# A change to a kernel

A Trainium2 kernel in raw Bass for eight cores. Each change is traced through the code before it is run; then its result is given, and at the end why.

## The inputs

From the reference program:

~~~python
kernel_name = 'mk_seq_preln_d2_jaxref_1024_bb2b7e'
~~~

The reference program's inputs, by name, type and shape, before any split over the cores:

~~~text
L0_attn_x: float32 [8, 2048, 1024]
L0_attn_Wz: float32 [1024, 1024]
L0_attn_bz: float32 [1024]
L0_attn_Wh: float32 [1024, 1024]
L0_attn_bh: float32 [1024]
L0_attn_gamma: float32 [1024]
L0_attn_beta: float32 [1024]
L0_ffn_W_fc: float32 [4096, 1024]
L0_ffn_b_fc: float32 [4096]
L0_ffn_A_fc: float32 [16, 1024]
L0_ffn_B_fc: float32 [4096, 16]
L0_ffn_W_proj: float32 [1024, 4096]
L0_ffn_b_proj: float32 [1024]
L0_ffn_A_proj: float32 [16, 4096]
L0_ffn_B_proj: float32 [1024, 16]
L1_attn_time_decay: float32 [1024]
L1_attn_time_first: float32 [1024]
L1_attn_time_mix_k: float32 [1, 1, 1024]
L1_attn_time_mix_v: float32 [1, 1, 1024]
L1_attn_time_mix_r: float32 [1, 1, 1024]
L1_attn_Wk: float32 [1024, 1024]
L1_attn_Wv: float32 [1024, 1024]
L1_attn_Wr: float32 [1024, 1024]
L1_attn_Wo: float32 [1024, 1024]
L1_ffn_weight: float32 [1024, 1024]
L1_ffn_aux_weight1: float32 [1024, 1024]
L1_ffn_aux_weight2: float32 [1024, 1024]
L1_ffn_bias: float32 [1024]
~~~

## The kernel

This version passes the check below. Parts that the changes do not touch are left out, as marked.

~~~python
import numpy as np
import concourse.bass as bass
import concourse.mybir as mybir
from concourse.bass_utils import run_bass_kernel_spmd
F32 = mybir.dt.float32
BF16 = mybir.dt.bfloat16
AF = mybir.ActivationFunctionType
OP = mybir.AluOpType
AX = mybir.AxisListType
P = 128
D = 1024
KT = 8
N = 512
NT = 4
T = N * NT
LN_EPS = 1e-5
MAGIC = 12582912.0
R_LOW = 40.0
KB = 1024
STEPS = 14
LNEXP = "natural_log_exp_and_others"
SIGM = "sigmoid_and_others"
GELU = "gelu_and_others"
NO = (0,) * STEPS
HALF = (slice(0, 4), slice(4, 8))
LN1_AT = {0: {1: range(0, 4), 2: range(4, 8)}, 1: {3: range(0, 4), 4: range(4, 8)}, 2: {5: range(0, 4), 6: range(4, 8)}}
ROW1_AT = {0: 3, 1: 5, 2: 7}
NORM1_AT = {0: {4: (0,), 5: (1,), 6: (2,), 7: (3,)}, 1: {6: (0,), 7: (1,), 8: (2,), 9: (3,)}, 2: {8: (0, 1), 9: (2,), 10: (3,)}}
HS_LATE = {6: range(0, 4), 7: range(4, 7)}
# ... lines 30 to 36 stand in the diff
FFCAP = {1: (0,) * 12 + (2, 2), 2: (1,) * 8 + (3,) * 6, 3: (1, 2) * 4 + (3,) * 6}
POST_Q, POST_F = 2, 3
FC_IN_L = (("fc", 24), ("fc", 25))
WO_AHEAD, WO_IN_F = 6, (0, 1, 2, 6, 7)
def group(i):
    hf, r = divmod(i, 24)
    if r < 16:
        return "fc", hf, 16 * hf + r, 8 * hf + r // 4
    return "pr", hf, r - 16, 8 * hf + 4 + (r - 16) // 2
def plan():
    quant, ff, n, i, step = {}, {}, 0, 0, 0
    while n < 64 or i < 48:
        t, s = divmod(step, STEPS) if step < NT * STEPS else (NT, step - NT * STEPS)
        q = QUANT.get(t, NO)[s] if t < NT else POST_Q
        f = FFCAP.get(t, NO)[s] if t < NT else POST_F
        before = i
        quant[t, s], ff[t, s] = [], []
        while q and n < 64 and (n < 12 or before > max(k for k in range(48) if group(k)[3] == n // 4 - 3)):
            quant[t, s].append(n)
            n, q = n + 1, q - 1
        have = n if t == NT else n - len(quant[t, s])
        while f and i < 48 and 4 * group(i)[3] + 3 < have and (i % 24 < 16 or before >= i - i % 24 + 16):
            ff[t, s].append(i)
            i, f = i + 1, f - 1
        step += 1
    return quant, ff, max(s for t, s in ff if t == NT) + 1
def max_of(c):
    w, r = divmod(c, 32)
    return (r // 16) * 8 + 4 * w + (r % 16) // 4, r % 4
def quant_buf(n):
    return n % 2 if n < Q_EARLY else (n - Q_EARLY) % 4
# ... lines 68 to 81 left out
    def at(self, *key):
        return self.sem, (self.known[key] if self.known is not None else self.by)
# ... lines 84 to 89 left out
    def wait_ge(self, sem, val):
        if self.met.get(sem.name, 0) < val:
            self.e.wait_ge(sem, val)
            self.met[sem.name] = val
class Ring:
    def __init__(self, banks):
        self.free = [(b, None) for b in banks]
        self.bank = {}
    def take(self, *key):
        b, before = self.free.pop(0)
        self.bank[key] = b
        return b, before
    def give(self, *key):
        self.free.append((self.bank[key], key))
def program(nc, known):
# ... lines 105 to 126 left out
    def at(name, off, shape, dt):
        return nc.alloc_sbuf_tensor_at(name, shape, dt, offset=base + off)
# ... lines 129 to 185 left out
    tw, vw, sw, gw, yw = Gate(te), Gate(ve), Gate(se), Gate(ge), Gate(sy)
# ... lines 187 to 206 left out
    RED, MXALL, QSC = ev("reduced"), ev("max_all"), ev("scale")
    G_, U_, SC = ev("gate_g"), ev("gate_u"), ev("scan_h")
# ... lines 209 to 211 left out
    XSUB, XH = ev("x1_sub"), ev("x1_hat")
# ... lines 213 to 236 left out
    L, F = Ring((0, 1, 2, 3)), Ring((6, 7))
    emptied = {"z": GC, "h": G_, "comp": CE, "lora": QW, "scale": QSC, "fc": HMD, "pr": X2,
               "k": EKD, "v": KVM, "r": ERL, "wo": X3, "last": YO, "mean": ROWA, "sq": VAR}
    quant_at, ff_at, post = plan()
# ... lines 241 to 252 left out
    def ring_of(kind, *key):
        if kind in ("comp", "lora") or kind in ("fc", "pr") and key[0] > 0 and (kind, key[1]) not in FC_IN_L:
            return F
        if kind in ("k", "v", "r") and key == (NT - 1, 0) or kind == "wo" and key[0] == NT - 1 and key[1] in WO_IN_F:
            return F
        return L
# ... lines 259 to 261 left out
    def pe():
        sq = [0, 3]
        turn = [None]
        lora_ring = [F]
        next_tile = []
        def bank(ring, kind, *key):
            b, before = ring.take(kind, *key)
            if before is not None:
                tw.wait_ge(*emptied[before[0]].at(*before[1:]))
            return ps(b)
        def stat(kind, t, kk, vector_sq=False):
            i = sq[0] % sq[1]
            sq[0] += 1
            if kk == 0:
                tw.wait_ge(*CONST.at())
                if kind in ("l3", "l4"):
                    bank(L, "mean", kind, t)
                    bank(L, "sq", kind, t)
                elif (kind, t) != PAIR_ORDER[0]:
                    bk, bt = PAIR_ORDER[PAIR_ORDER.index((kind, t)) - 1]
                    if bk == "h":
                        tw.wait_ge(*HMUL.at(bt, KT - 1))
                    elif bk == "x":
                        tw.wait_ge(*XH.at(bt, 1))
                    elif bt == 0:
                        tw.wait_ge(*XH.at("ln1", 1))
                    else:
                        tw.wait_ge(*ROWA.at("l", bt))
                        tw.wait_ge(*VAR.at("l", bt))
            bs, bq = stat_banks(kind, t)
            tw.wait_ge(*SQ.at(kind, t, kk))
            if vector_sq:
                tw.wait_ge(*SQV.at(kind, t, kk))
            te.matmul(bs, ONES[:], SQC[i][:], start=(kk == 0), stop=(kk == KT - 1))
            te.matmul(bq, ONES[:], SQQ[i][:], start=(kk == 0), stop=(kk == KT - 1)).then_inc(PST.mark(kind, t, kk), 1)
            if kind in ("l3", "l4") and kk == KT - 1:
                L.give("mean", kind, t)
                L.give("sq", kind, t)
        def gate(t, m):
            ms = slice(m % 4 * P, (m % 4 + 1) * P)
            tw.wait_ge(*WZD[m // 4].at())
            b = bank(L, "z", t, m)
            for kk in range(KT):
                if t == 0:
                    tw.wait_ge(*XH.at("ln1", kk // 4))
                else:
                    tw.wait_ge(*XN1.at(t, kk // 2))
                ins = te.matmul(b, WZb[:, m // 4, kk, ms], XB[t % 2][:, kk, :], start=(kk == 0), stop=(kk == KT - 1))
            ins.then_inc(PZ.mark(t, m), 1)
            tw.wait_ge(*WHD[m // 4].at())
            b = bank(L, "h", t, m)
            for kk in range(KT):
                ins = te.matmul(b, WHb[:, m // 4, kk, ms], XB[t % 2][:, kk, :], start=(kk == 0), stop=(kk == KT - 1))
            ins.then_inc(PH.mark(t, m), 1)
            L.give("z", t, m)
            if t == 0 or m > 0:
                L.give("h", t, m)
        def comp(i):
            r, h = (i % 16) // 2, i % 2
            hs = slice(h * N, (h + 1) * N)
            if i < 16:
                tw.wait_ge(*A1D.at())
                tw.wait_ge(*A2D.at())
                lw, rw, c = A1b, A2b, r
            else:
                tw.wait_ge(*W1D[r // 4].at())
                tw.wait_ge(*CE.at(14 + h))
                lw, rw, c = W1b[r // 4], PPb, r % 4
            b = bank(F, "comp", i)
# ... lines 331 to 333 left out
            F.give("comp", i)
        def scale(w):
            tw.wait_ge(*MXC.at(w))
            b = bank(L, "scale", w)
            te.matmul(b[:, 0:1], ONE1[:], MX[0:1, 33:34], start=True, stop=True).then_inc(PSC.mark(w), 1)
            L.give("scale", w)
        def lora(n):
            j, u = divmod(n, 4)
            hf, i = divmod(j, 8)
            if i < 4:
                c = 4 * hf + i
                tw.wait_ge(*LSC.at("fc"))
# ... lines 346 to 352 left out
            else:
                tw.wait_ge(*LSC.at("pr"))
# ... lines 355 to 365 left out
        def ffn_w(g):
            tw.wait_ge(*(QW.at(4 * g + 3, 1) if g < 16 else FPD[g % 3].at(g)))
            return FP[g % 3]
        def fc(t, f):
# ... lines 370 to 372 left out
            tw.wait_ge(*(XH.at(0, 1) if t == 0 else XFD.at(t)))
# ... lines 374 to 381 left out
            if f == 31 and t + 1 < NT:
                stream[turn[0]].append(("xf", t + 1))
        def pr(t, hf, m):
# ... lines 385 to 387 left out
            ring = L if t == 0 else F
            b = bank(ring, "pr", t, hf, m)
            for kk in range(16):
                tw.wait_ge(*HMD.at(t, 16 * hf + kk))
# ... lines 392 to 396 left out
        def give_back(g):
            if 16 <= g + 3 < 16 * NT:
                stream[turn[0]].append(("fp", g + 3))
        def l1_w(n):
            tw.wait_ge(*(LWC if n < 10 else LWD)[n % 3].at(n))
            return LW[n % 3]
        def l1_give(n):
            if 10 <= n + 3 < 12 * NT:
                (stream[turn[0]] if (n + 3) % 12 >= 3 or turn[0] == NT else next_tile).append(("l1", n + 3))
        def kvr(v, m):
            n = 12 * v + m
            w = l1_w(n)[:, 0:3 * D].rearrange("p (k c) -> p k c", k=KT)
            tw.wait_ge(*MIX.at(v, KT - 1, 2))
            for j, (done, kind) in enumerate(((PK, "k"), (PV, "v"), (PR_, "r"))):
                b = bank(L, kind, v, m)
# ... lines 412 to 414 left out
            for kind in "krv":
                L.give(kind, v, m)
            l1_give(n)
        def kvr_begin(v, kks):
            w = l1_w(12 * v)[:, 0:3 * D].rearrange("p (k c) -> p k c", k=KT)
            for kk in kks:
                tw.wait_ge(*MIX.at(v, kk, 2))
                for j, (done, kind) in enumerate(((PK, "k"), (PV, "v"), (PR_, "r"))):
                    b = bank(F, kind, v, 0) if kk == 0 else ps(F.bank[kind, v, 0])
                    ins = te.matmul(b, w[:, kk, j * P:(j + 1) * P], XM[j][:, kk, :], start=(kk == 0), stop=(kk == KT - 1))
                    if kk == KT - 1:
                        ins.then_inc(done.mark(v, 0), 1)
            if kk == KT - 1:
                for kind in "krv":
                    F.give(kind, v, 0)
                l1_give(12 * v)
        def wo(v, m):
# ... lines 432 to 435 left out
            for kk in range(KT):
                tw.wait_ge(*RW.at(v, kk))
# ... lines 438 to 442 left out
        def wo_begin(v):
            for kk in range(KT):
                tw.wait_ge(*RW.at(v, kk))
# ... lines 446 to 455 left out
        def last(v, m):
            n = 12 * v + 10 + m // 4
            w = l1_w(n)[:].rearrange("p (k c) -> p k c", k=KT)
            b = bank(L, "last", v, m)
            for kk in range(KT):
                tw.wait_ge(*X4.at(v, kk // 4))
                ins = te.matmul(b, w[:, kk, (m % 4) * P:(m % 4) * P + P], RWb[:, kk, :], start=(kk == 0), stop=(kk == KT - 1))
            ins.then_inc(PLA.mark(v, m), 1)
            L.give("last", v, m)
            if m % 4 == 3:
                l1_give(n)
        for kk in range(KT):
            stat("l", 0, kk, kk % 2 == 0)
        gate(0, 0)
        ncomp, nfill, nl3, ended = 0, 0, 0, []
        for t in range(NT + 1):
            for s in range(STEPS if t < NT else post):
                turn[0] = (t, s)
                stream[t, s] = []
                quants = list(quant_at[t, s])
                if (t, s) == (2, 0):
                    lora_ring[0] = L
                    L.free += F.free
                    F.free = []
                if t in (2, 3) and s == 11:
                    quants = quants[soon:]
                if quants:
                    lora(quants.pop(0))
                if t < NT and s == 8:
                    stat("h", t, 7)
                if 0 < t < NT and s == 0:
                    L.give("h", t, 0)
                if t < NT and s < 7:
                    gate(t, s + 1)
                if t + 1 < NT and s == 11:
                    gate(t + 1, 0)
                if quants and t < NT and s in (0, 1, 2, 3, 4, 5, 6, 7, 8, 11):
# ... lines 493 to 506 stand in the diff
                    else:
                        pr(0, hf, num)
                        while t == NT and nl3 <= num - 2:
                            stat("l3", 0, nl3)
                            nl3 += 1
                if quants and t < NT:
                    lora(quants.pop(0))
                if t in (2, 3) and s == 10:
                    soon = 3 - len(quant_at[t, 10])
                    for n in quants + quant_at[t, 11][:soon]:
                        lora(n)
                    quants = []
                if t < NT and s == 10:
                    for kk in range(KT):
                        stat("x", t, kk)
                for kk in LN1_AT.get(t, {}).get(s, ()):
                    stat("l", t + 1, kk)
                if t < NT:
                    for kk in HS_AT[t].get(s, ()):
                        stat("h", t, kk)
                for n in quants:
                    lora(n)
                for _ in range(COMP.get(t, NO)[s] if t < NT else 0):
                    comp(ncomp)
                    ncomp += 1
                for _ in range(FILL.get(t, NO)[s] if t < NT else 0):
# ... lines 533 to 538 stand in the diff
            stream[t] = []
            def fcs(a, b):
                for f in range(a, b):
                    fc(t, f)
            def prs(hf, a, b):
                for m in range(a, b):
                    pr(t, hf, m)
                    if hf == 1 and m >= 2:
                        stat("l3", t, m - 2)
            fcs(0, 2)
            stat("l3", v, 6)
            stat("l3", v, 7)
            fcs(2, 16)
            prs(0, 0, 5)
            for m in range(0, KT, 2):
                kvr(v, m)
                kvr(v, m + 1)
                if m > 0:
                    prs(0, 4 + m // 2, 5 + m // 2)
            if t < NT - 1:
                fcs(16, 22)
                for m in range(KT):
                    wo(v, m)
                    if m >= 2:
                        stat("l4", v, m - 2)
                fcs(22, 23)
                stat("l4", v, 6)
                stat("l4", v, 7)
                fcs(23, 32)
                for m in range(KT):
                    last(v, m)
            else:
                fcs(16, 32)
            prs(1, 0, 8)
            stream[t] += next_tile
            next_tile.clear()
        v = NT - 1
        turn[0] = NT
        stream[NT] = []
        for m in range(KT):
            wo(v - 1, m)
            if m == 1:
                stat("l3", v, 6)
                stat("l3", v, 7)
            if m >= 2:
# ... lines 584 to 593 stand in the diff
        for kk in range(4):
            stat("l4", v, kk, kk % 2 == 1)
        for m in range(WO_AHEAD, KT):
            wo(v, m)
        for kk in range(4, KT):
            stat("l4", v, kk, kk % 2 == 1)
        for m in range(KT):
            last(v, m)
    def bank_of(kind, *key):
        return ps((F if (kind,) + key in F.bank else L).bank[(kind,) + key])
    def stat_banks(kind, t):
        if kind in ("l3", "l4"):
            return bank_of("mean", kind, t), bank_of("sq", kind, t)
        return ps(4), ps(5)
    def dve():
        ve.memset(ONES[:], 1.0 / D).then_inc(CONST.mark("ones"), 1)
        ve.memset(ONE1[:], 1.0).then_inc(CONST.mark("one1"), 1)
        ve.memset(CAR[:], 0.0).then_inc(CONST.mark("car"), 1)
        ve.memset(MX[:], 0.0).then_inc(CONST.mark(), 1)
        vw.wait_ge(*SMD.at())
        ve.tensor_scalar(DR[:, 0:8], SM[:, 0:8], -1.0, None, OP.mult).then_inc(DR1.mark("neg"), 1)
        ve.tensor_scalar(DR[:, 8:16], SM[:, 8:16], 0.5, None, OP.add).then_inc(DR1.mark(), 1)
        def var_rows(kind, t):
            bs, bq = stat_banks(kind, t)
            vw.wait_ge(*PST.at(kind, t, KT - 1))
            vw.wait_ge(*ROWA.at(kind, t))
            if kind in ("h", "x") or (kind, t) == ("l", 0):
                ve.tensor_sub(bq, bq, SQT[:]).then_inc(VAR.mark(kind, t), 1)
            else:
                rs = RS[1 if kind == "l4" else 0]
                ve.tensor_sub(rs[:], bq, rs[:]).then_inc(VAR.mark(kind, t), 1)
        def gate(t, m):
# ... lines 626 to 635 left out
            if t > 0:
                vw.wait_ge(*CARH.at(t - 1))
                vw.wait_ge(*XH.at(t - 1, 1))
            init = 0.0 if t == 0 else CAR[:, m:m + 1]
            ve.tensor_tensor_scan(H[:, m, :], CG[i][:], SG[i][:], init, OP.mult, OP.subtract).then_inc(SC.mark(t, m), 1)
# ... lines 641 to 672 left out
        def x1_sub(t):
            bs, _ = stat_banks("x", t)
            vw.wait_ge(*PST.at("x", t, KT - 1))
            vw.wait_ge(*X1.at(t, KT - 1))
            for i, hs in enumerate(HALF):
                ve.tensor_sub(H[:, hs, :], X[t][:, hs, :], bc(bs, 4)).then_inc(XSUB.mark(t, i), 1)
        def x1_scale(t):
            _, bq = stat_banks("x", t)
            vw.wait_ge(*XSUB.at(t, 1))
            vw.wait_ge(*ROW.at("x", t))
            vw.wait_ge(*PH.at(t, KT - 1))
            out = XF if t == 0 else XB[t % 2]
            for i, hs in enumerate(HALF):
                ve.tensor_mul(out[:, hs, :], H[:, hs, :], bc(bq, 4)).then_inc(XH.mark(t, i), 1)
        def reduce(c):
# ... lines 688 to 692 left out
            ve.tensor_reduce(MX[:, col:col + 1], MB[c % 4][:], AX.X, OP.max, apply_absolute_value=True).then_inc(RED.mark(c), 1)
            if col == 31:
                vw.wait_ge(*RED.at(c))
# ... lines 696 to 737 left out
        def mix(v, ks):
            mu, rs = MU[0], RS[0]
            vw.wait_ge(*ROW.at("l3", v))
            if v == 0:
                vw.wait_ge(*PH.at(3, KT - 1))
                vw.wait_ge(*XH.at(3, 1))
                vw.wait_ge(*XNO[0].at(2))
            else:
                vw.wait_ge(*PR_.at(v - 1, KT - 1))
            for kk in ks:
                i = kk % 2
                xn, dx = XN[i], DX[i]
                if (v, kk) >= (0, 2):
                    vw.wait_ge(*MIX.at(*((v, kk - 2) if kk >= 2 else (v - 1, kk + 6)), 2))
                vw.wait_ge(*X2.at(v, 1, kk))
                ve.tensor_sub(xn[:, 1:N + 1], X[v][:, kk, :], mu[:]).then_inc(MIXC.mark(v, kk, "sub"), 1)
                ve.tensor_copy(xn[:, 0:1], CAR[:, 8 + kk:9 + kk]).then_inc(MIXC.mark(v, kk, "first"), 1)
                vw.wait_ge(*MIXC.at(v, kk, "sub"))
                ve.tensor_mul(xn[:, 1:N + 1], xn[:, 1:N + 1], rs[:]).then_inc(MIXC.mark(v, kk, "mul"), 1)
                vw.wait_ge(*MIXC.at(v, kk, "mul"))
                ve.tensor_sub(dx[:], xn[:, 1:N + 1], xn[:, 0:N]).then_inc(MIXC.mark(v, kk, "dx"), 1)
                if v < NT - 1:
                    ve.tensor_copy(CAR[:, 8 + kk:9 + kk], xn[:, N:N + 1]).then_inc(MIXC.mark(v, kk, "keep"), 1)
                vw.wait_ge(*MIXC.at(v, kk, "dx"))
                for j in range(3):
                    ve.scalar_tensor_tensor(XM[j][:, kk, :], dx[:], SM[:, 64 + 8 * j + kk:65 + 8 * j + kk],
                                            xn[:, 0:N], OP.mult, OP.add).then_inc(MIX.mark(v, kk, j), 1)
# ... lines 765 to 792 left out
                fa = CAR[:, 40 + m:41 + m]
                ve.tensor_mul(ALF[:, 0:1], ca, fa).then_inc(ALFI.mark(v, m, "a"), 1)
                ve.tensor_mul(BET[:, 0:1], cb, fa).then_inc(ALFI.mark(v, m), 1)
            else:
                ve.memset(ALF[:, 0:1], 0.0).then_inc(ALFI.mark(v, m, "a"), 1)
                ve.memset(BET[:, 0:1], 0.0).then_inc(ALFI.mark(v, m), 1)
            ew = DR[:, 24 + m:25 + m].to_broadcast([P, N])
            eu = DR[:, 16 + m:17 + m]
            vw.wait_ge(*KVM.at(v, m))
            vw.wait_ge(*ALFI.at(v, m))
            vw.wait_ge(*DR2.at())
            ve.tensor_tensor_scan(ALF[:, 1:N + 1], ew, num[:], ALF[:, 0:1], OP.mult, OP.add).then_inc(SCA.mark(v, m), 1)
            ve.tensor_tensor_scan(BET[:, 1:N + 1], ew, EK[i][:], BET[:, 0:1], OP.mult, OP.add).then_inc(SCB.mark(v, m), 1)
            vw.wait_ge(*SCA.at(v, m))
            ve.scalar_tensor_tensor(num[:], num[:], eu, ALF[:, 0:N], OP.mult, OP.add).then_inc(N1.mark(v, m), 1)
            if v < NT - 1:
                ve.tensor_copy(ca, ALF[:, N:N + 1]).then_inc(CARC.mark(v, m, "a"), 1)
            vw.wait_ge(*SCB.at(v, m))
            ve.scalar_tensor_tensor(den[:], EK[i][:], eu, BET[:, 0:N], OP.mult, OP.add).then_inc(D1.mark(v, m), 1)
            if v < NT - 1:
                ve.tensor_copy(cb, BET[:, N:N + 1]).then_inc(CARC.mark(v, m), 1)
            vw.wait_ge(*D1.at(v, m))
            vw.wait_ge(*ERD.at(v, m))
            if v < NT - 1:
                vw.wait_ge(*CARC.at(v, m))
            ve.scalar_tensor_tensor(den[:], ER[i][:], 1.0, den[:], OP.add, OP.mult).then_inc(D2.mark(v, m), 1)
        def rwkv(v, m):
            vw.wait_ge(*DRC.at(v, m))
            vw.wait_ge(*N1.at(v, m))
            if v > 0:
                vw.wait_ge(*PLA.at(v - 1, KT - 1))
# ... lines 824 to 836 stand in the diff
                if v == NT - 1 and m % 2 == 0 and m > 0:
                    square(m - 1)
            if v == NT - 1:
                square(KT - 1)
        def ln4_norm(v):
            mu, rs = MU[1], RS[1]
            vw.wait_ge(*PWO.at(v, KT - 1))
            vw.wait_ge(*RW.at(v, KT - 1))
            vw.wait_ge(*X3.at(v, KT - 1))
            vw.wait_ge(*ROWA.at("l4", v, "mu"))
            for hf, hs in enumerate(HALF):
                ve.tensor_sub(HX[hf][:], X[v][:, hs, :], bc(mu[:], 4)).then_inc(L4S.mark(v, hf), 1)
            vw.wait_ge(*ROW.at("l4", v))
# ... lines 850 to 858 stand in the diff
            if kk >= 3:
                vw.wait_ge(*PST.at("l", 0, kk - 3))
            vw.wait_ge(*xin_ready(0, kk))
            ve.tensor_mul(SQQ[kk % 3][:], X[0][:, kk, :], X[0][:, kk, :]).then_inc(SQV.mark("l", 0, kk), 1)
        var_rows("l", 0)
        bs, bq = stat_banks("l", 0)
        for i, hs in enumerate(HALF):
            ve.tensor_sub(H[:, hs, :], X[0][:, hs, :], bc(bs, 4)).then_inc(XSUB.mark("ln1", i), 1)
        vw.wait_ge(*XSUB.at("ln1", 1))
        vw.wait_ge(*ROW.at("l", 0))
        for i, hs in enumerate(HALF):
            ve.tensor_mul(XB[0][:, hs, :], H[:, hs, :], bc(bq, 4)).then_inc(XH.mark("ln1", i), 1)
        for i, hs in enumerate(HALF):
            vw.wait_ge(*XH.at("ln1", i))
            ve.tensor_add(X[0][:, hs, :], X[0][:, hs, :], XB[0][:, hs, :]).then_inc(YS.mark(0, 2 * i + 1), 1)
        nfill, ended, scaled, late = 0, [], [], []
        for t in range(NT + 1):
            for s in range(STEPS if t < NT else post):
                quants = list(quant_at[t, s])
                fills = range(nfill, nfill + (FILL.get(t, NO)[s] if t < NT else 0))
                nfill += len(fills)
                if t < NT and s < 8:
                    gate(t, s)
                if t < NT and s == 7:
                    vw.wait_ge(*SC.at(t, 7))
                    ve.tensor_copy(CAR[:, 0:8], H[:, :, N - 1]).then_inc(CARH.mark(t), 1)
                if ROW1_AT.get(t) == s:
                    var_rows("l", t + 1)
                if t < NT and s == 9:
# ... lines 888 to 894 stand in the diff
                for hf, num in late:
                    pr_add(0, hf, num)
                late = []
                if scaled:
                    scale_end(scaled.pop())
                scaled, ended = ended, []
                for c in fills:
                    reduce(c)
                    if c % 32 == 31:
                        ended.append("fc" if c == 31 else "pr")
                for n in quants:
                    quant(n)
                if t < NT and s == 8:
                    var_rows("h", t)
# ... lines 909 to 915 stand in the diff
                        late.append((hf, num))
                    elif kind == "pr":
                        pr_add(0, hf, num)
        def wkvs(v, t):
            k_max(v, 0)
            for m in range(KT):
                if m + 1 < KT:
                    k_max(v, m + 1)
                wkv(v, m)
                if m > 0:
                    rwkv(v, m - 1)
                if t < NT and m % 2 == 0:
                    pr_add(t, 0, 4 + m // 2)
            rwkv(v, KT - 1)
        for t in range(1, NT):
            v = t - 1
            def pr_adds(hf, a, b):
                for m in range(a, b):
                    pr_add(t, hf, m)
            var_rows("l3", v)
            mix(v, range(0, 6))
            pr_adds(0, 0, 1)
            mix(v, range(6, 7))
            pr_adds(0, 1, 2)
            mix(v, range(7, 8))
            pr_adds(0, 2, 4)
            wkvs(v, t)
            if t < NT - 1:
                wo_add(v)
                var_rows("l4", v)
                ln4_norm(v)
                last(v)
# ... lines 948 to 961 stand in the diff
        ln4_norm(v)
        last(v)
    def act():
        table = [None]
        def act_set(name):
            if table[0] != name:
                se.preload_act_table_set(name)
                table[0] = name
        slots = [None, None, None]
        sq = [0, 3]
        sqt = [None]
        def stat(kind, t, kk, src, vector_sq=False):
            i = sq[0] % sq[1]
            sq[0] += 1
            if slots[i] is not None:
                sw.wait_ge(*PST.at(*slots[i]))
            slots[i] = (kind, t, kk)
            if vector_sq:
                se.activation(SQC[i][:], src, AF.Copy).then_inc(SQ.mark(kind, t, kk), 1)
            else:
                se.activation(SQC[i][:], src, AF.Copy).then_inc(SQ.mark(kind, t, kk, "copy"), 1)
                se.activation(SQQ[i][:], src, AF.Square).then_inc(SQ.mark(kind, t, kk), 1)
        def row_a(kind, t):
            bs, bq = stat_banks(kind, t)
            sw.wait_ge(*PST.at(kind, t, KT - 1))
            if kind in ("h", "x") or (kind, t) == ("l", 0):
                if sqt[0] is not None:
                    sw.wait_ge(*VAR.at(*sqt[0]))
                sqt[0] = (kind, t)
                se.activation(SQT[:], bs, AF.Square).then_inc(ROWA.mark(kind, t), 1)
            else:
# ... lines 993 to 1016 left out
        def gate(t, m):
# ... lines 1018 to 1021 left out
            if (t, m) >= (0, 2):
                sw.wait_ge(*SC.at(*((t, m - 2) if m >= 2 else (t - 1, m + 6))))
# ... lines 1024 to 1039 left out
        def add_b(t):
            sw.wait_ge(*XSUB.at(t, 1))
            for k in range(KT):
                se.activation(X[t][:, k, :], X[t][:, k, :], AF.Identity, bias=SM[:, 32 + k:33 + k]).then_inc(XB_.mark(t, k), 1)
# ... lines 1044 to 1071 left out
        for t in range(NT + 1):
            for s in range(STEPS if t < NT else post):
                if t == NT and s == 0:
                    sq[:] = [0, 2]
                for n in quant_at[t, s]:
                    if n in (0, 16):
                        lora_scale("fc" if n == 0 else "pr")
                if t < NT and s < 7:
                    gate(t, s + 1)
                if t < NT and s == 8:
                    sw.wait_ge(*SC.at(t, 7))
                    stat("h", t, 7, H[:, 7, :])
                    row_a("h", t)
                    row_b("h", t)
                if t < NT and s == 10:
                    for kk in range(KT):
                        sw.wait_ge(*X1.at(t, kk))
                        stat("x", t, kk, X[t][:, kk, :])
                    row_a("x", t)
                if t < NT and s == 11:
                    row_b("x", t)
                if t + 1 < NT and s == 12:
                    gate(t + 1, 0)
                for kk in LN1_AT.get(t, {}).get(s, ()):
                    sw.wait_ge(*xin_ready(t + 1, kk))
                    stat("l", t + 1, kk, X[t + 1][:, kk, :])
                if ROW1_AT.get(t) == s + 1:
                    row_a("l", t + 1)
                if ROW1_AT.get(t) == s:
                    row_b("l", t + 1)
                if t < NT:
# ... lines 1103 to 1109 stand in the diff
                    ncomp += 1
                for i in ff_at[t, s]:
                    kind, hf, num, _ = group(i)
                    if kind == "fc":
                        gelu(0, num)
# ... lines 1115 to 1120 stand in the diff
            act_set(LNEXP)
            sw.wait_ge(*KMX.at(v, m))
            if (v, m) >= (0, 2):
                sw.wait_ge(*D1.at(*((v, m - 2) if m >= 2 else (v - 1, m + 6))))
            elif v == 0:
                sw.wait_ge(*SC.at(3, KT - 1))
            se.activation(EK[i][:], bank_of("k", v, m), AF.Exp, bias=nmx).then_inc(EKD.mark(v, m), 1)
            if v > 0:
                se.activation(CAR[:, 40 + m:41 + m], nmo, AF.Exp, scale=-1.0, bias=nmx).then_inc(CF.mark(v, m), 1)
            sw.wait_ge(*PR_.at(v, m))
            if (v, m) >= (0, 2):
                sw.wait_ge(*D2.at(*((v, m - 2) if m >= 2 else (v - 1, m + 6))))
            se.activation(ER[i][:], bank_of("r", v, m), AF.Relu, bias=SM[:, 122:123]).then_inc(ERL.mark(v, m), 1)
            sw.wait_ge(*ERL.at(v, m))
            se.activation(ER[i][:], ER[i][:], AF.Exp, scale=-1.0, bias=SM[:, 122:123]).then_inc(ERD.mark(v, m), 1)
        def recip(v, m):
            den = DEN[m % 4]
            sw.wait_ge(*D2.at(v, m))
            se.activation(den[:], den[:], AF.Ln).then_inc(DLN.mark(v, m), 1)
            sw.wait_ge(*DLN.at(v, m))
            se.activation(den[:], den[:], AF.Exp, scale=-1.0).then_inc(DRC.mark(v, m), 1)
        def l4_rows(v):
            for kk in range(KT):
                sw.wait_ge(*X3.at(v, kk))
                stat("l4", v, kk, X[v][:, kk, :], v == NT - 1 and kk % 2 == 1)
            row_a("l4", v)
            row_b("l4", v)
        def kvrs(v):
            for m in range(KT):
                kvr(v, m)
                if m >= 1:
# ... lines 1152 to 1157 left out
        def tanhs(v):
            act_set(GELU)
            for m in range(KT):
                b = bank_of("last", v, m)
# ... lines 1162 to 1178 left out
                gelus(22, 32)
                tanhs(v)
            else:
                gelus(19, 32)
            for kk in range(6):
                stat_x2(t, kk)
        v = NT - 1
        stat_x2(v, 6)
        stat_x2(v, 7)
        row_a("l3", v)
        row_b("l3", v)
        l4_rows(v - 1)
        tanhs(v - 1)
        kvrs(v)
        l4_rows(v)
        tanhs(v)
    def pool():
        def cast(e, out, in_):
            ge.dma_start(out=out, in_=in_, max_dma_last_dim=8192).then_inc(e.mark(), 16)
        def max_one(w):
            gw.wait_ge(*MXALL.at(w))
            if w == "pr":
                gw.wait_ge(*PSC.at("fc"))
            ge.tensor_reduce(MX[0:1, 33:34], MX[:, 32:33], AX.C, OP.max).then_inc(MXC.mark(w), 1)
        gw.wait_ge(*XIN[0, 1].at())
        for h in range(2):
            cast(WZD[h], WZb[:, h], WZ[h])
            cast(WHD[h], WHb[:, h], WH[h])
            if h == 0:
                gw.wait_ge(*WZD[0].at())
        nfill, ncomp = 0, 0
# ... lines 1210 to 1216 stand in the diff
                for _ in range(COMP.get(t, NO)[s]):
                    ncomp += 1
                    if ncomp == 16:
                        gw.wait_ge(*PC.at(15))
                        cast(W1D[1], W1b[1][:], W1T[1])
                    if ncomp == 24:
                        gw.wait_ge(*PC.at(23))
                        cast(LORD, LOR[:], LORI)
                for _ in range(FILL.get(t, NO)[s]):
                    nfill += 1
                    if nfill in (32, 64):
                        max_one("fc" if nfill == 32 else "pr")
        def l1_cast(n):
            if n >= 3:
                gw.wait_ge(*l1_w_used(n - 3))
                gw.wait_ge(*L1S[n - 3].at())
            else:
                gw.wait_ge(*PH.at(3, KT - 1))
            out, src = (LW[n % 3][:, 0:3 * D], KVR[n]) if n < 8 else (LW[n % 3][:], WO[n - 8])
            ge.dma_start(out=out, in_=src, max_dma_last_dim=8192).then_inc(LWC[n % 3].mark(n), 16)
        def l1_store(n):
            gw.wait_ge(*LWC[n % 3].at(n))
            out, src = (KVRD[n], LW[n % 3][:, 0:3 * D]) if n < 8 else (WOD[n - 8], LW[n % 3][:])
# ... lines 1240 to 1247 stand in the diff
                gw.wait_ge(*YO.at(v, 4 * h + 3))
                ge.dma_start(out=YT[:, v, 4 * h:4 * h + 4, :], in_=X[v][:, 4 * h:4 * h + 4, :]).then_inc(YOUT[v, h].mark(), 16)
    def sp():
        def x_half(t, h):
            sy.dma_start(out=X[t][:, 4 * h:4 * h + 4, :], in_=XT[:, t, 4 * h:4 * h + 4, :]).then_inc(XIN[t, h].mark(), 16)
        def max_load(c):
            j, u = max_of(c)
            if c >= 4:
                yw.wait_ge(*RED.at(c - 4))
            sy.dma_start(out=MB[c % 4][:], in_=WQ[j, :, u * D:(u + 1) * D]).then_inc(MBD[c % 4].mark(c), 16)
        def quant_load(n):
            j, u = divmod(n, 4)
            b = quant_buf(n)
            before = [p for p in range(n) if quant_buf(p) == b]
            if before:
                yw.wait_ge(*QW.at(before[-1], 1))
            elif b < 2:
                yw.wait_ge(*PC.at(15))
            else:
                yw.wait_ge(*XN1.at(3, 3))
            sy.dma_start(out=QB[b][:], in_=WQ[j, :, u * D:(u + 1) * D]).then_inc(QBD[b].mark(n), 16)
        def quant_store(j):
            yw.wait_ge(*QW.at(4 * j + 3, 1))
            sy.dma_start(out=QD[j], in_=FP[j % 3][:]).then_inc(QDO[j % 3].mark(j), 16)
        def x2n_store(t):
            yw.wait_ge(*XH.at(t, 1))
            sy.dma_start(out=XND[t], in_=XB[t % 2][:]).then_inc(XNO[t % 2].mark(t), 16)
        def x2n_load(t):
            yw.wait_ge(*PFC.at(t - 1, 31))
            yw.wait_ge(*XNO[t % 2].at(t))
# ... lines 1278 to 1291 left out
                yw.wait_ge(*L1S[n - 3].at())
            sy.dma_start(out=out[:, 0:3 * D if i < 8 else 4 * D], in_=src).then_inc(LWD[n % 3].mark(n), 16)
        def stream_loads(step):
            for kind, n in stream[step]:
                if kind == "fp":
                    ffn_load(n)
                elif kind == "l1":
                    l1_load(n)
                else:
                    x2n_load(n)
        sy.dma_start(out=SM[:], in_=SMI).then_inc(SMD.mark(), 16)
        x_half(0, 0)
        x_half(0, 1)
        yw.wait_ge(*WHD[0].at())
        x_half(1, 0)
        x_half(1, 1)
        for c in range(4):
            max_load(c)
        nload, ncomp, nquant = 4, 0, 0
        for t in range(NT + 1):
            for s in range(STEPS if t < NT else post):
                for _ in range(FILL.get(t, NO)[s] if t < NT else 0):
                    if nload < 64:
                        max_load(nload)
                        nload += 1
                if (t, s) == (0, 12):
                    x_half(2, 0)
                    x_half(2, 1)
                for _ in range(COMP.get(t, NO)[s] if t < NT else 0):
                    ncomp += 1
                    if ncomp == 32:
# ... lines 1323 to 1329 stand in the diff
                        quant_store(n // 4)
                    ahead = 2 if n + 2 < Q_EARLY + 2 else 4
                    while nquant < 64 and nquant <= n + ahead:
                        quant_load(nquant)
                        nquant += 1
                if (t, s) == (1, 5):
                    quant_load(0)
                    quant_load(1)
                    nquant = 2
                if (t, s) == (2, 2):
                    yw.wait_ge(*RED.at(63))
# ... lines 1341 to 1346 stand in the diff
            for h in range(2):
                yw.wait_ge(*YOUT[t, h].at())
        for e in (PLA, YO, TNH, RW):
            yw.wait_ge(*e.end())
    pe()
    dve()
    act()
    pool()
    sp()
    return {name: e.count for name, e in evs.items()}
def new_bass():
    return bass.Bass("TRN2", target_bir_lowering=False, dynamic_dma_scratch_size=4096)
def build():
    known = program(new_bass(), None)
    nc = new_bass()
    assert program(nc, known) == known
    return nc
def _prep_shared(inputs):
    f = np.float32
    c = np.ascontiguousarray
    def lhs(w):
        return c(np.asarray(w, f).reshape(KT, P, -1).transpose(1, 0, 2))
    def halves(w):
        return c(np.asarray(w, f).reshape(KT, P, 2, N).transpose(2, 1, 0, 3))
    def col(v, n):
        return np.asarray(v, f).reshape(n, P).T
    sm = np.zeros((P, 128), f)
    sm[:, 0:8] = col(inputs["L0_attn_bz"], 8)
    sm[:, 8:16] = col(inputs["L0_attn_bh"], 8)
    sm[:, 16:24] = col(inputs["L0_attn_gamma"], 8)
    sm[:, 24:32] = col(inputs["L0_attn_beta"], 8)
# ... lines 1378 to 1418 left out
def kernel(**inputs):
# ... lines 1420 to 1423 left out
    for b in range(8):
        xt = x[b].T.reshape(KT, P, NT, N).transpose(1, 2, 0, 3)
        in_maps.append(dict(XT=np.ascontiguousarray(xt), **shared))
    res = run_bass_kernel_spmd(nc, in_maps, core_ids=list(range(8)))
    out = []
    for r in res.results:
        y = np.asarray(r["YT"], np.float32)
        out.append(y.transpose(2, 0, 1, 3).reshape(D, T).T)
    return np.stack(out, axis=0)
~~~

## The check

Each version is built for the chip and then run in the instruction-level simulator with its race detector on. The run must end, and the outputs must be finite and agree with the reference within bounds. A version can fail by a data race, a semaphore race, a deadlock, NaN or inf, wrong values, a read of memory that it has not written, or a refusal by the build. The simulator fills memory that was never written with NaN and refuses most reads of bytes that still belong to an earlier tile.

## Change 1, to the kernel above

~~~diff
--- before.py
+++ after.py
@@ -30,7 +30,7 @@
 HS_SOON = {3: range(0, 2), 4: range(2, 4), 5: range(4, 5), 6: range(5, 6), 7: range(6, 7)}
 HS_AT = {0: HS_SOON, 1: HS_LATE, 2: {7: range(0, 7)}, 3: HS_SOON}
 COMP = {0: (0, 0, 0, 0, 0, 0, 0, 2, 3, 3, 3, 3, 2, 2), 1: (2, 2, 2, 2, 2, 2, 2, 0, 0, 0, 0, 0, 0, 0)}
-FILL = {0: (0, 1, 1, 2, 2, 2, 2, 2, 3, 2, 2, 2, 2, 1), 1: (3, 3, 3, 2, 2, 2, 3, 2, 3, 2, 2, 3, 2, 2),
+FILL = {0: (0, 0, 1, 2, 2, 2, 2, 2, 3, 2, 2, 2, 2, 2), 1: (2, 2, 2, 3, 3, 3, 3, 2, 3, 2, 2, 3, 2, 2),
         2: (2, 2, 2, 0, 0, 0, 0, 0, 0, 0, 0, 0, 0, 0)}
 QUANT = {1: (0, 0, 0, 0, 0, 0, 0, 0, 1, 1, 1, 1, 2, 2), 2: (1, 1, 1, 2, 2, 2, 2, 2, 2, 2, 2, 2, 2, 2),
          3: (2, 2, 2, 2, 2, 2, 2, 2, 3, 2, 3, 2, 3, 2)}
@@ -493,14 +493,11 @@
                     lora(quants.pop(0))
                 if t == NT and s == 0:
                     sq[:] = [0, 2]
-                    tw.wait_ge(*XH.at(3, 1))
-                    L.free.append((4, None))
-                    F.free += [L.free.pop(0), L.free.pop(0), (5, None)]
                 if ended:
                     scale(ended.pop())
                 for e, i in enumerate(ff_at[t, s]):
                     kind, hf, num, _ = group(i)
-                    if quants and t < NT and e == (1 if s == 13 else 2):
+                    if quants and t < NT and e == 2:
                         lora(quants.pop(0))
                     if kind == "fc":
                         fc(0, num)
@@ -533,6 +530,9 @@
                     nfill += 1
                     if nfill in (32, 64):
                         ended.append("fc" if nfill == 32 else "pr")
+        tw.wait_ge(*XH.at(3, 1))
+        L.free.append((4, None))
+        F.free += [L.free.pop(0), L.free.pop(0), (5, None)]
         for t in range(1, NT):
             v = t - 1
             turn[0] = t
@@ -584,10 +584,13 @@
                 stat("l4", v - 1, m - 2)
         stat("l4", v - 1, 6)
         stat("l4", v - 1, 7)
-        kvr_begin(v, range(0, 4))
-        for m in range(KT):
+        kvr_begin(v, range(0, 5))
+        for m in range(5):
             last(v - 1, m)
-        kvr_begin(v, range(4, 8))
+        kvr_begin(v, range(5, 7))
+        for m in range(5, KT):
+            last(v - 1, m)
+        kvr_begin(v, range(7, 8))
         for m in range(1, KT):
             kvr(v, m)
         wo_begin(v)
@@ -824,13 +827,13 @@
             else:
                 vw.wait_ge(*XNO[1].at(3))
             ve.tensor_mul(RWb[:, m, :], NUM[m % 4][:], DEN[m % 4][:]).then_inc(RW.mark(v, m), 1)
-        def wo_add(v):
+        def wo_add(v, ms=range(KT)):
             def square(m):
                 vw.wait_ge(*X3.at(v, m))
                 if m > 1:
                     vw.wait_ge(*PST.at("l4", v, m - 2))
                 ve.tensor_mul(SQQ[m % 2][:], X[v][:, m, :], X[v][:, m, :]).then_inc(SQV.mark("l4", v, m), 1)
-            for m in range(KT):
+            for m in ms:
                 vw.wait_ge(*PWO.at(v, m))
                 vw.wait_ge(*X2.at(v, 1, m))
                 ve.tensor_add(X[v][:, m, :], X[v][:, m, :], bank_of("wo", v, m)).then_inc(X3.mark(v, m), 1)
@@ -850,9 +853,9 @@
             for hf, hs in enumerate(HALF):
                 vw.wait_ge(*L4S.at(v, hf))
                 ve.tensor_mul(RWb[:, hs, :], HX[hf][:], bc(rs[:], 4)).then_inc(X4.mark(v, hf), 1)
-        def last(v):
+        def last(v, ms=range(KT)):
             vw.wait_ge(*L4S.at(v, 1))
-            for m in range(KT):
+            for m in ms:
                 vw.wait_ge(*TNH.at(v, m))
                 ve.tensor_add(X[v][:, m, :], X[v][:, m, :], bank_of("last", v, m)).then_inc(YO.mark(v, m), 1)
         for kk in range(0, KT, 2):
@@ -888,7 +891,7 @@
                     h_scale(t)
                 if t < NT and s == 10:
                     h_add(t)
-                if t < NT and s == 12:
+                if t < NT - 1 and s == 12:
                     x1_scale(t)
                 for j in NORM1_AT.get(t, {}).get(s, ()):
                     norm1(t + 1, j)
@@ -909,7 +912,11 @@
                     h_sub(t)
                 if t < NT and s == 11:
                     var_rows("x", t)
-                    x1_sub(t)
+                    if t < NT - 1:
+                        x1_sub(t)
+                if (t, s) == (NT, post - 1):
+                    x1_sub(NT - 1)
+                    x1_scale(NT - 1)
                 for i in ff_at[t, s]:
                     kind, hf, num, _ = group(i)
                     if kind == "pr" and t < NT:
@@ -948,14 +955,16 @@
             pr_adds(1, 0, 8)
         v = NT - 1
         var_rows("l3", v)
-        wo_add(v - 1)
-        mix(v, range(0, 3))
+        for i in range(4):
+            wo_add(v - 1, range(2 * i, 2 * i + 2))
+            mix(v, range(i, i + 1))
         var_rows("l4", v - 1)
-        mix(v, range(3, 4))
+        mix(v, range(4, 5))
         ln4_norm(v - 1)
-        mix(v, range(4, 7))
-        last(v - 1)
+        mix(v, range(5, 7))
+        last(v - 1, range(0, 3))
         mix(v, range(7, 8))
+        last(v - 1, range(3, 8))
         wkvs(v, NT)
         wo_add(v)
         var_rows("l4", v)
@@ -1103,7 +1112,7 @@
                     for kk in HS_AT[t].get(s, ()):
                         sw.wait_ge(*SC.at(t, kk))
                         stat("h", t, kk, H[:, kk, :])
-                if t < NT and s == 13:
+                if t < NT - 1 and s == 13:
                     add_b(t)
                 for _ in range(COMP.get(t, NO)[s] if t < NT else 0):
                     comp(ncomp)
@@ -1115,6 +1124,7 @@
                     while kind == "pr" and t == NT and nl3 <= num - 2:
                         stat_x2(0, nl3)
                         nl3 += 1
+        add_b(NT - 1)
         def kvr(v, m):
             i = m % 2
             nmx, nmo = CAR[:, 16 + m:17 + m], CAR[:, 24 + m:25 + m]
@@ -1210,7 +1220,7 @@
         for t in range(NT):
             for s in range(STEPS):
                 if (t, s) == (0, 2):
-                    gw.wait_ge(*RED.at(nfill - 1))
+                    gw.wait_ge(*SC.at(0, 0))
                     cast(A1D, A1b[:], A1T)
                     cast(A2D, A2b[:], A2I)
                     cast(W1D[0], W1b[0][:], W1T[0])
@@ -1240,8 +1250,9 @@
             ge.dma_start(out=out, in_=src).then_inc(L1S[n].mark(), 16)
         for n in range(10):
             l1_cast(n)
-            if n >= 1:
-                l1_store(n - 1)
+            if n >= 2:
+                l1_store(n - 2)
+        l1_store(8)
         l1_store(9)
         for v in range(NT):
             for h in range(2):
@@ -1323,7 +1334,7 @@
                         yw.wait_ge(*CE.at(31))
                         for h in range(2):
                             sy.dma_start(out=WCD[h], in_=WCe[:, :, h * N:(h + 1) * N]).then_inc(WCO.mark(h), 16)
-                if t < NT and t > 0 and s == 12:
+                if 0 < t < NT - 1 and s == 12:
                     x2n_store(t)
                 for n in quant_at[t, s]:
                     if n % 4 == 3:
@@ -1341,6 +1352,7 @@
                     x_half(3, 0)
                     x_half(3, 1)
                 stream_loads((t, s))
+        x2n_store(NT - 1)
         for t in range(1, NT + 1):
             stream_loads(t)
         for t in range(NT):
~~~

### Trace

1. The hunks in order.
- `FILL` rows 0 and 1 are redistributed.
- PE: the `XH.at(3, 1)` wait and the hand-over of banks 4 and 5 move from (NT,0) to after the step loop; `lora` at s=13 is placed at e==2.
- PE tail: `kvr_begin` is cut as 0-4, 5-6, 7, with `last` 0-4 and 5-7 between.
- DVE: `wo_add` and `last` gain a range; `x1_sub(3)` and `x1_scale(3)` move to (NT, post-1); the tail interleaves `wo_add`, `mix` and `last`.
- ACT: `add_b(3)` moves after the loop.
- Pool: the A1 casts wait for `SC.at(0, 0)`; `l1_store` lags by two.
- SP: `x2n_store(3)` moves after the loop.

2. `FILL` sums. Row 0 is 0+0+1+2·5+3+2·5 = 24, as before. Row 1 is 2·3+3·4+2+3+2+2+3+2+2 = 34, as before. Row 2 gives 6, for a total of 64, so every column is still reduced. Column 31 falls at (1,3): 24+6 = 30 before it, 33 after. PE then issues `scale("fc")` at (1,4) and DVE reaches `scale_end` at (1,5); the first quant is at (1,8). On Pool the 24th comp, with its `PC.at(23)`, comes at (1,2), before `max_one`. SP's load c waits `RED.at(c - 4)`, the reduce of the same step. The counts agree on all queues.

3. Pool at (0,2). `nfill` would now be 0 there, and `RED.at(-1)` has no mark; the line is replaced by `SC.at(0, 0)`. That scan needs `PZ` and `PH` of (0,0), hence `WZD[0]` and `WHD[0]`, whose casts precede on the same queue. No cycle arises. The first `comp` at (0,7) still waits `A1D`.

4. Does the bank hand-over still count right? At (2,0) `L.free += F.free`, so L owns six banks. In post, fc and pr of t=0, lora and scale all use L, and F is not taken. At the end `l3` of t=0 still holds mean and sq (6 and 7 are issued after `fcs(0, 2)`), so L.free has four; plus bank 4 makes five, and two pops plus bank 5 put three in F. L then owns five, two of them held. The popped tuples carry their `before` keys, so `bank` still waits `emptied`. Banks 4 and 5 are reused only after `XH.at(3, 1)`, whose producer waited `XSUB.at(3, 1)` and `ROW.at("x", 3)`; the DVE reads of both banks are complete.

5. Can PE's wait and DVE's late x1 block each other? `x1_sub(3)` waits `PST("x",3,7)` and `X1(3,7)`; `x1_scale(3)` waits `ROW("x",3)`, issued by ACT at (3,11), and `PH(3,7)`. All precede post. On DVE they stand before the last step's `pr_add`s, which need only PE and ACT work ahead of PE's moved wait. ACT's `add_b(3)` waits `XSUB.at(3, 1)`, after its post work, and the printed DVE post lines need nothing behind it. No cycle.

6. Are H, X[3], XB[1] overwritten in the longer window? X[3] is written by `add_b(3)` after XSUB, so `x1_sub` reads it without the bias as before. `mix(0, ...)` waits `XH.at(3, 1)`. ACT's first `EK` write needs `KMX`, which DVE issues after that mix. `rwkv` with v=0 waits `XNO[1].at(3)` before writing `RWb`. Pool's first casts into LW wait only `PH(3,7)`, at either position of x1. The offsets are left out, but the printed waits cover the users that follow x1.

7. SP: `x2n_store(3)` waits `XH.at(3, 1)` and precedes `stream_loads(1)`. The step streams contain `x2n_load(1)`, which waits `XNO[1].at(1)`; store 3 comes later on that queue, so the count cannot be met by it. `x2n_load(3)` belongs to stream 2, later still.

8. `lora` at s=13: for t=1 the cap is two ffs, so the lora falls to the trailing loop. `ff` needs groups quantised in earlier steps (`have` subtracts this step), so no ff needs the delayed lora. A ring bank waits only on a previous holder, issued earlier on PE, and DVE's `late` adds precede its next quants. Order holds.

9. Pool stores: at n=3, `l1_cast(3)` waits `L1S[0]`, and store 0 was issued at n=2. At n=9 it waits `L1S[6]`, issued at n=8; the loop leaves store 7 at n=9, then 8 and 9. Each store waits `LWC[n%3].at(n)` before cast n+3 is issued on that semaphore, so no count is ambiguous.

10. The tail. PE: wo(2,·), l4 stats, then MIX(3,0..4), `last` 0-4, MIX 5-6, `last` 5-7, MIX 7. DVE: pairs of `wo_add` with mix 0..3, `var_rows("l4",2)`, mix 4, `ln4_norm(2)`, mix 5-6, `last` 0-2, mix 7, `last` 3-7. Mix needs `ROW("l3",3)`, which ACT issues before `l4_rows(2)`, and `PR_(2,7)`, already past. PE's wo banks need X3 in order, and the mixes between wait for no later PE work.

11. Banks for `last`: L owns five, all given back after stat l4 7. `last` 0-4 take banks whose holders are wo, mean or sq, emptied by X3, ROWA and VAR. `last` 5, 6, 7 need YO(2,0), YO(2,1), YO(2,2): exactly the `range(0, 3)` that DVE does before mix 7. Those need TNH(2,0..2), from ACT after `l4_rows(2)` and PLA 0-2, already issued. No cycle. `kvr_begin` holds F's three banks and gives them at kk=7; start and stop still fall on kk=0 and 7. LW slots: tiles 34, 35, 36 use 1, 2, 0, with the give order unchanged.

12. One remaining place: mix 4 now precedes `ln4_norm(2)`, which writes `HX`. Whether HX shares bytes with XM, XN or DX is in left-out lines; the printed wait on `RW(v,7)` bears on the NUM/DEN reads, and mixes 0-3 already preceded it. No fault follows from the printed lines.

13. Weighed: no fault was found. The riskiest new access is PE's `last(2, 5..7)` reuse of L banks before mix 7, closed by `last(v - 1, range(0, 3))`. Next is H held longer, closed by the `XH.at(3, 1)` wait in `mix`. The forecast is a pass, with the hidden offsets as the residual doubt.

Verdict before the run: it passes the check (chance of passing: 83 in 100).

### Result

The version passed the check. It also gave the right result on a Trainium2 chip.

## Why change 1 passed

A near version deadlocked:

~~~text
DeadlockException: Deadlock detected!
simulate(): machine quiescent with 5 timeline(s) still parked — deadlock:
  Core 0: PE waits for DVE, DVE waits for PE.
  Core 0: PE is stuck at I-5242 (EventSemaphore, just before kernel.py:462): y_sum (Sem197) is 16 and must be >= 17. DVE I-8211 (TensorTensor, kernel.py:857) would add 1, but comes 6 instructions after I-8205, where DVE is stuck; 15 more instructions would add to it.
  Core 0: DVE is stuck at I-8205 (EventSemaphore, just before kernel.py:772): k_mm (Sem225) is 24 and must be >= 25. PE I-5278 (Matmult, kernel.py:424) would add 1, but comes 36 instructions after I-5242, where PE is stuck; 7 more instructions would add to it.
[cut]
~~~

From that version to this one:

~~~diff
--- before.py
+++ after.py
@@ -586,7 +586,10 @@
         stat("l4", v - 1, 7)
         kvr_begin(v, range(0, 5))
-        for m in range(KT):
+        for m in range(5):
             last(v - 1, m)
-        kvr_begin(v, range(5, 8))
+        kvr_begin(v, range(5, 7))
+        for m in range(5, KT):
+            last(v - 1, m)
+        kvr_begin(v, range(7, 8))
         for m in range(1, KT):
             kvr(v, m)
@@ -851,7 +854,7 @@
                 vw.wait_ge(*L4S.at(v, hf))
                 ve.tensor_mul(RWb[:, hs, :], HX[hf][:], bc(rs[:], 4)).then_inc(X4.mark(v, hf), 1)
-        def last(v):
+        def last(v, ms=range(KT)):
             vw.wait_ge(*L4S.at(v, 1))
-            for m in range(KT):
+            for m in ms:
                 vw.wait_ge(*TNH.at(v, m))
                 ve.tensor_add(X[v][:, m, :], X[v][:, m, :], bank_of("last", v, m)).then_inc(YO.mark(v, m), 1)
@@ -923,6 +926,4 @@
         def wkvs(v, t):
             k_max(v, 0)
-            if v == NT - 1:
-                last(v - 1)
             for m in range(KT):
                 if m + 1 < KT:
@@ -961,5 +962,8 @@
         mix(v, range(4, 5))
         ln4_norm(v - 1)
-        mix(v, range(5, 8))
+        mix(v, range(5, 7))
+        last(v - 1, range(0, 3))
+        mix(v, range(7, 8))
+        last(v - 1, range(3, 8))
         wkvs(v, NT)
         wo_add(v)
~~~

The riskiest place is the reuse of the L banks by `last(2, 5)` to `last(2, 7)`. L owns five banks there, so `last(2, 5)` takes the bank of `last(2, 0)`, and `bank` makes PE wait for `YO` of (2, 0). That is `y_sum` 17, after 8 adds for each of v = 0 and v = 1.

In the near version DVE ran `mix(v, range(5, 8))` and then `k_max(v, 0)` before `last(v - 1)`. Its `k_mm` wait for 25 is the first product of v = 3, since 24 belong to v = 0 to 2. PE makes that product only at kk = 7, behind `last(2, 5)` to `last(2, 7)`. The message shows this loop: PE waits with `y_sum` at 16, and DVE's next add comes 6 instructions after the point where DVE is stuck.

In this version `last(v - 1, range(0, 3))` stands before `mix(v, range(7, 8))`, and `last(v - 1, range(3, 8))` before `wkvs(v, NT)`. The three adds that PE needs thus come before any DVE wait on v = 3's product.

The deciding rule comes from the code: a ring bank is retaken only after its earlier holder's release event, so that event must not stand behind a wait on the retaker's later work.

The trace in hindsight. Step 11 decided it: five L banks, and `last` 5, 6, 7 needing YO(2,0), YO(2,1), YO(2,2), "exactly the `range(0, 3)` that DVE does before mix 7". The near run fits the count of five: 17 is the first add of v = 2, and the 36 instructions from I-5242 to I-5278 match the 24 products of `last(2, 5)` to `last(2, 7)`, two more `YO` waits, three `MIX` waits and seven products of `kvr_begin`.

One detail of step 8 is false. For t=1 at s=13 the first lora is popped before the ffs, and the one that is left is taken by `if quants and t < NT:` right after the ff loop, so the trailing loop `for n in quants:` gets none. The conclusion stands, since no ff of that step needs that lora.

Step 6 and step 12 rested on left-out buffer offsets, and step 11 on left-out tanh lines for PLA. The simulator pass settles these doubts for the simulator, and the chip run gave the right result as well.

To carry over. When work is reordered across two in-order queues that share a bank ring, count the ring's banks, find the first reuse, and check that its release is issued on the other queue before any wait for work behind that reuse.
